# A change to a kernel

A Trainium2 kernel in raw Bass. Each change is traced through the code before it is run; then its result is given, and at the end why.

## The inputs

From the reference program:

~~~python
kernel_name = 'mk_dlrm_tower_d1_rec_r8_594f99'
~~~

The reference program's inputs, by name, type and shape:

~~~text
dense_ctx: float32 [1024, 16]
ids: int32 [1024, 39]
tbl_0: float32 [125000, 16]
tbl_1: float32 [125000, 16]
tbl_2: float32 [1000, 16]
tbl_3: float32 [1250, 16]
tbl_4: float32 [125000, 16]
tbl_5: float32 [1250, 16]
tbl_6: float32 [12500, 16]
tbl_7: float32 [1000, 16]
tbl_8: float32 [125000, 16]
tbl_9: float32 [12500, 16]
tbl_10: float32 [125000, 16]
tbl_11: float32 [1250, 16]
tbl_12: float32 [1250, 16]
tbl_13: float32 [125000, 16]
tbl_14: float32 [1000, 16]
tbl_15: float32 [12500, 16]
tbl_16: float32 [1000, 16]
tbl_17: float32 [12500, 16]
tbl_18: float32 [12500, 16]
tbl_19: float32 [1000, 16]
tbl_20: float32 [1000, 16]
tbl_21: float32 [125000, 16]
tbl_22: float32 [12500, 16]
tbl_23: float32 [125000, 16]
tbl_24: float32 [12500, 16]
tbl_25: float32 [125000, 16]
tbl_26: float32 [1000, 16]
tbl_27: float32 [125000, 16]
tbl_28: float32 [1250, 16]
tbl_29: float32 [12500, 16]
tbl_30: float32 [12500, 16]
tbl_31: float32 [1000, 16]
tbl_32: float32 [1000, 16]
tbl_33: float32 [12500, 16]
tbl_34: float32 [1250, 16]
tbl_35: float32 [125000, 16]
tbl_36: float32 [1250, 16]
tbl_37: float32 [12500, 16]
tbl_38: float32 [1250, 16]
W_top1: float32 [272, 512]
b_top1: float32 [512]
W_top2: float32 [512, 256]
b_top2: float32 [256]
W_top3: float32 [256, 1]
L0_rec_W0: float32 [128, 1521]
L0_rec_W1: float32 [128, 4992]
~~~

## The kernel

This version passes the check below.

~~~python
from contextlib import ExitStack
import concourse.bass as bass
import numpy as np
from concourse import mybir
F32 = mybir.dt.float32
F32R = mybir.dt.float32r
BF16 = mybir.dt.bfloat16
I32 = mybir.dt.int32
ALU = mybir.AluOpType
ACT = mybir.ActivationFunctionType
B, FIELDS, D, H = 1024, 39, 16, 128
HID1, HID2 = 512, 256
P = 128
BANK = 512
TILES = B // P
COLS = P * D
SHIFTS = 3
CH = SHIFTS * FIELDS
NCH = -(-(FIELDS // 2 + 1) // SHIFTS)
UNITS = 2 * NCH
HALF = COLS // 2
GRP = P // D
QUARTERS = COLS // BANK
GROUPS = BANK // P
FE = FIELDS + 1
A_AT, E_AT = 0, CH
DT = BANK * 2 // P
KT1, MT1 = 3, HID1 // P
MT2 = HID2 // P
NS, NB, NP, NX = 3, 4, 4, 2
HIGH_LEAD = 2
OWN_LAG = 2
def beside_units():
    work = [("x1t0", 0, 2 * BANK)]
    for q in range(QUARTERS):
        if q + 1 < QUARTERS:
            work += [("ecols", q + 1, P), (f"x1t{q + 1}", 0, 2 * BANK)]
        for g in range(GROUPS):
            if q == QUARTERS - 1 and g < 2:
                work.append((f"turn{g}", 0, DT * P))
            work.append((f"g{q * GROUPS + g}", 0, 4 * GRP * FE))
    work += [(f"a{q}", 0, BANK) for q in range(QUARTERS)]
    work += [("z2", f, 4 * P) for f in range(FIELDS)]
    work += [("h1", m, 4 * KT1 * P) for m in range(MT1)] + [("h2", m, 4 * MT1 * P) for m in range(MT2)]
    work += [("y", 0, 4 * MT2 * P)]
    total, at, units = sum(w for *_, w in work), 0, [[] for _ in range(UNITS)]
    for piece, n, w in work:
        units[(at + w // 2) * UNITS // total].append((piece, n))
        at += w
    return units
BESIDE = beside_units()
LAST_PIECE = {"z2": FIELDS - 1, "h1": MT1 - 1, "h2": MT2 - 1}
PREPARE = ("turn0", "turn1", "a0", "a1", "a2", "a3")
def unit_of(piece, n=0):
    return next(u for u in range(UNITS) if (piece, n) in BESIDE[u])
ECOLS0_AT = UNITS - 5
SPLIT_AT = unit_of("turn0") - 2
def scalar_uses(previous, following):
    pieces = dict.fromkeys(piece for unit in BESIDE for piece, _ in unit if piece != "ecols")
    return [x for x in pieces if (following if x in PREPARE else previous)]
FULL, FINAL = scalar_uses(True, True), scalar_uses(True, False)
assert len(PREPARE) % NS == 0 and len(FULL) % NS == 0 and len(FINAL) % NS == 0
class Step:
    def __init__(self, i, t, kind="full"):
        self.i, self.t = i, t
        self.layer0 = kind != "tail"
        self.previous = kind != "first"
        self.following = kind in ("first", "full")
        self.order = scalar_uses(self.previous, self.following)
        self.before = (len(PREPARE) if kind == "first" else
                       2 * len(PREPARE) + (TILES - 2) * len(FULL) + len(FINAL) if kind == "tail" else
                       i * (2 * len(FULL)) + (2 * len(PREPARE) + (t - 1) * len(FULL)))
    def tile(self, scale, plus):
        return self.i * (2 * scale) + (self.t * scale + plus)
    def count_before(self, use):
        order = FULL if self.layer0 else FINAL
        return self.before + (order.index(use) + 1 - len(order))
    def count(self, use):
        return self.before + (self.order.index(use) + 1)
def slot(s, u, tiles_on=0):
    return ((s.t + tiles_on) * UNITS + u) % NP
class Opening(Step):
    def __init__(self):
        super().__init__(0, -1, "first")
        self.before = 0
def steps(eng, opening, step):
    opening(Opening())
    step(Step(0, 0, "first"))
    with eng.Fori(0, TILES // 2 - 1) as j:
        step(Step(j, 1))
        step(Step(j + 1, 0))
    step(Step(TILES // 2 - 1, 1, "final"))
    step(Step(TILES // 2, 0, "tail"))
def cin_tower(nc, ids, tables, dense_t, w0_ij, w0_ji, w1_t, w_top1, w_top2, w_top3, b_top1, b_top2,
              pick, ident_bf, ident_f, own_rows, out):
    with ExitStack() as ctx:
        def sb(name, shape, dt=F32):
            return ctx.enter_context(nc.sbuf_tensor(name, shape, dt))
        def psum(name, shape):
            return ctx.enter_context(nc.psum_tensor(name, shape, F32))
        def sem(name):
            return ctx.enter_context(nc.semaphore(name))
        pick_sb = sb("pick_sb", [CH, CH + FE], BF16)
        idb = sb("idb", [P, P], BF16)
        idf = sb("idf", [P, P])
        own = sb("own", [P, GRP])
        w0h = sb("w0h", [CH, NCH, H], F32R)
        w0l = sb("w0l", [CH, NCH, H], F32R)
        w1_sb = sb("w1_sb", [H, FIELDS, H])
        wt1 = sb("wt1", [P, KT1, HID1])
        wt2 = sb("wt2", [P, MT1, HID2])
        wt3 = sb("wt3", [P, MT2, P])
        bt1 = sb("bt1", [P, MT1])
        bt2 = sb("bt2", [P, MT2])
        dense_sb = sb("dense_sb", [P, B])
        idx = [sb(f"idx{t}", [P, FIELDS], I32) for t in range(2)]
        emb = [sb(f"emb{t}", [P, FIELDS, D]) for t in range(2)]
        rest = sb("rest", [P, FIELDS, D])
        parts = sb("parts", [P, D, 3, FIELDS], BF16)
        emb_t = [sb(f"emb_t{t}", [CH, P, D], BF16) for t in range(2)]
        opa = [sb(f"opa{t}", [CH, COLS]) for t in range(2)]
        opb = [sb(f"opb{n}", [CH, HALF]) for n in range(NB)]
        prod = [sb(f"prod{n}", [CH, HALF]) for n in range(NP)]
        prod_h = [sb(f"prod_h{n}", [CH, HALF], F32R) for n in range(NP)]
        prod_l = [sb(f"prod_l{n}", [CH, HALF], F32R) for n in range(NP)]
        x1 = sb("x1", [H, COLS])
        x1t = [sb(f"x1t{n}", [P, GROUPS, H]) for n in range(2)]
        ediag = [sb(f"ediag{n}", [P, GROUPS, GRP, FE]) for n in range(2)]
        g_sb = sb("g_sb", [H, FE, P])
        z2 = sb("z2", [H, P])
        h1 = sb("h1", [P, MT1, P])
        h2 = sb("h2", [P, MT2, P])
        y = sb("y", [1, B])
        w0_raw = [prod[n][:, 0:NCH * H].rearrange("p (c h) -> p c h", c=NCH) for n in range(2)]
        w0s = x1[0:CH, 0:NCH * H].rearrange("p (c h) -> p c h", c=NCH)
        x1_ps = psum("x1_ps", [P, COLS])
        s_ps = [psum(f"s_ps{n}", [P, BANK]) for n in range(NS)]
        ecol_ps = psum("ecol_ps", [P, BANK])
        loads = sem("loads")
        pads_ready = sem("pads_ready")
        w0_sum = sem("w0_sum")
        w0_high = sem("w0_high")
        w0_ready = sem("w0_ready")
        idx_ready = [sem(f"idx_ready{t}") for t in range(2)]
        tile_begun = sem("tile_begun")
        gathered = [sem(f"gathered{t}") for t in range(2)]
        part0_ready = sem("part0_ready")
        rest_ready = sem("rest_ready")
        part1_ready = sem("part1_ready")
        part2_ready = sem("part2_ready")
        s_full = sem("s_full")
        s_drained = sem("s_drained")
        a_ready = sem("a_ready")
        b_ready = [sem(f"b_ready{n}") for n in range(NB)]
        multiplied = sem("multiplied")
        high_ready = sem("high_ready")
        low_ready = sem("low_ready")
        unit_done = sem("unit_done")
        x1_ready = sem("x1_ready")
        ecol_full = sem("ecol_full")
        ediag_ready = sem("ediag_ready")
        y_stored = sem("y_stored")
        LOADS = [(pick_sb[:, :], pick.bitcast(BF16)), (idb[:, :], ident_bf.bitcast(BF16)),
                 (w0_raw[0], w0_ij), (w0_raw[1], w0_ji),
                 (idf[:, :], ident_f), (own[:, :], own_rows), (w1_sb[:, :, :], w1_t),
                 (wt2[:, :, :], w_top2.rearrange("(k p) n -> p k n", p=P)),
                 (wt3[:, :, :], w_top3.rearrange("(k p) n -> p k n", p=P)),
                 (bt1[:, :], b_top1), (bt2[:, :], b_top2),
                 (wt1[:, 0:2, :], w_top1[0:2 * P].rearrange("(k p) n -> p k n", p=P)),
                 (wt1[0:D, 2, :], w_top1[2 * P:2 * P + D]), (dense_sb[0:D, :], dense_t)]
        PADDED = 2
        block = ctx.enter_context(nc.Block())
        @block.sync
        def _(sp):
            def opening(_):
                for n, (dst, src) in enumerate(LOADS):
                    if n == len(LOADS) - PADDED:
                        sp.wait_ge(pads_ready, 2)
                    sp.dma_start(dst, src).then_inc(loads, 16)
            def step(s):
                if not s.layer0:
                    return
                for u in range(UNITS):
                    c, half = divmod(u, 2)
                    slot = (s.t * UNITS + u) % NB
                    cols = slice(half * HALF, (half + 1) * HALF)
                    if u == 0:
                        sp.wait_ge(a_ready, s.tile(1, 1))
                    sp.wait_ge(multiplied, s.tile(UNITS, u + 1))
                    for k in range(SHIFTS):
                        shift = SHIFTS * c + k
                        sp.dma_start(opb[slot][k * FIELDS:(k + 1) * FIELDS, :],
                                     opa[s.t][shift:shift + FIELDS, cols]).then_inc(b_ready[slot], 16)
            steps(sp, opening, step)
            tail = Step(TILES // 2, 0, "tail")
            sp.wait_ge(s_drained, tail.count("y") + NS)
            sp.dma_start(out, y[:, :]).then_inc(y_stored, 16)
            sp.wait_ge(y_stored, 16)
        @block.gpsimd
        def _(pool):
            nc.gpsimd.dma_start(idx[0][:, :], ids[0]).then_inc(idx_ready[0], 16)
            with pool.Fori(0, TILES // 2) as j:
                for t in range(2):
                    pool.wait_ge(idx_ready[t], j * 16 + 16)
                    pool.wait_ge(rest_ready, j * 2 + (t + 1))
                    pool.sem_inc(tile_begun, 1)
                    for f in range(FIELDS):
                        nc.gpsimd.indirect_dma_start(emb[t][:, f, :], None, tables[f],
                                                     bass.IndirectOffsetOnAxis(idx[t][:, f:f + 1], 0)
                                                     ).then_inc(gathered[t], 16)
                        if f == FIELDS // 2:
                            pool.wait_ge(rest_ready, j * 2 + (t + 2))
                            pool.sem_inc(tile_begun, 1)
                            nc.gpsimd.dma_start(idx[1 - t][:, :], ids[bass.ds(j * 2 + (t + 1), 1)].rearrange(
                                "a p f -> (a p) f")).then_inc(idx_ready[1 - t], 16)
            pool.wait_ge(idx_ready[0], (TILES // 2 + 1) * 16)
        @block.tensor
        def _(pe):
            def ring(s, use):
                pe.wait_ge(s_drained, s.count(use))
                return s_ps[s.order.index(use) % NS]
            def await_drained(s, use):
                pe.wait_ge(s_drained, s.count(use) + NS)
            def turn(s, half):
                bank = ring(s, f"turn{half}")[:, :].bitcast(BF16)
                if half == 0:
                    for part in (part0_ready, part1_ready, part2_ready):
                        pe.wait_ge(part, s.tile(1, 2))
                for d in range(DT):
                    mm = nc.tensor.transpose(bank[0:CH, d * P:(d + 1) * P],
                                             parts[:, half * DT + d, :, :].rearrange("p a f -> p (a f)"), idb[:, :])
                mm.then_inc(s_full, 1)
            def quarter(t, q):
                return emb_t[t][:, :, :].rearrange("p b d -> p (b d)")[:, q * BANK:(q + 1) * BANK]
            def operand_a(s, q):
                if q == 0:
                    await_drained(s, "turn1")
                nc.tensor.matmul(ring(s, f"a{q}")[0:CH, :], pick_sb[:, A_AT:A_AT + CH], quarter(1 - s.t if s.t >= 0 else 0, q),
                                 start=True, stop=True).then_inc(s_full, 1)
            def unit(s, u):
                c, half = divmod(u, 2)
                pe.wait_ge(low_ready, s.tile(UNITS, u + 1))
                if c == 0:
                    pe.wait_ge(x1_ready, s.tile(NX, half + 1))
                n = slot(s, u)
                passes = ((w0h, prod_h[n]), (w0h, prod_l[n]), (w0l, prod_h[n]))
                for k, (w, x) in enumerate(passes):
                    for q in range(2):
                        mm = nc.tensor.matmul(x1_ps[:, half * HALF + q * BANK:half * HALF + (q + 1) * BANK],
                                              w[:, c, :], x[:, q * BANK:(q + 1) * BANK],
                                              start=(c == 0 and k == 0),
                                              stop=(c == NCH - 1 and k == len(passes) - 1))
                mm.then_inc(unit_done, 1)
            def ecols(s, q):
                t = s.t if q == 0 else 1 - s.t
                pe.wait_ge(ediag_ready, s.tile(QUARTERS, (q or QUARTERS) - QUARTERS + 1))
                for g in range(GROUPS):
                    mm = nc.tensor.matmul(ecol_ps[:, g * FE:(g + 1) * FE], quarter(t, q)[:, g * P:(g + 1) * P],
                                          pick_sb[:, E_AT:E_AT + FE], start=True, stop=True)
                mm.then_inc(ecol_full, 1)
            def x1_turn(s, q):
                pe.wait_ge(x1_ready, s.tile(NX, q // 2 + 1))
                bank = ring(s, f"x1t{q}")
                for g in range(GROUPS):
                    at = (q * GROUPS + g) * P
                    mm = nc.tensor.transpose(bank[:, g * P:(g + 1) * P], x1[:, at:at + P], idf[:, :])
                mm.then_inc(s_full, 1)
            def interact(s, n):
                q, g = divmod(n, GROUPS)
                if g == 0:
                    await_drained(s, f"x1t{q}")
                    pe.wait_ge(ediag_ready, s.tile(QUARTERS, q - QUARTERS + 2))
                nc.tensor.matmul(ring(s, f"g{n}")[:, 0:GRP * FE], x1t[q % 2][:, g, :],
                                 ediag[q % 2][:, g, :, :].rearrange("p b f -> p (b f)"),
                                 start=True, stop=True).then_inc(s_full, 1)
            def layer1(s, f):
                if f == 0:
                    await_drained(s, f"g{QUARTERS * GROUPS - 1}")
                    ring(s, "z2")
                mm = nc.tensor.matmul(s_ps[s.order.index("z2") % NS][:, 0:P], w1_sb[:, f, :], g_sb[:, f, :],
                                      start=(f == 0), stop=(f == FIELDS - 1))
                if f == FIELDS - 1:
                    mm.then_inc(s_full, 1)
            def dense_layer(s, use, needs, w, rows, m, outs):
                if m == 0:
                    await_drained(s, needs)
                    ring(s, use)
                for k, x in enumerate(rows):
                    mm = nc.tensor.matmul(s_ps[s.order.index(use) % NS][:, m * P:(m + 1) * P],
                                          w[:, k, m * P:(m + 1) * P], x,
                                          start=(k == 0), stop=(k == len(rows) - 1))
                if m == outs - 1:
                    mm.then_inc(s_full, 1)
            def beside(s, u):
                for piece, n in BESIDE[u]:
                    if not (s.following if piece in PREPARE else s.previous):
                        continue
                    if piece == "ecols":
                        ecols(s, n)
                    elif piece == "z2":
                        layer1(s, n)
                    elif piece == "h1":
                        dense_layer(s, "h1", "z2", wt1, (g_sb[:, FIELDS, :], z2[:, :],
                                                         dense_sb[:, bass.ds(s.tile(P, -P), P)]), n, MT1)
                    elif piece == "h2":
                        dense_layer(s, "h2", "h1", wt2, [h1[:, k, :] for k in range(MT1)], n, MT2)
                    elif piece == "y":
                        dense_layer(s, "y", "h2", wt3, [h2[:, k, :] for k in range(MT2)], n, 1)
                    elif piece.startswith("x1t"):
                        x1_turn(s, int(piece[3:]))
                    elif piece.startswith("turn"):
                        turn(s, int(piece[4:]))
                    elif piece.startswith("a"):
                        operand_a(s, int(piece[1:]))
                    elif piece.startswith("g"):
                        interact(s, int(piece[1:]))
            def opening(s):
                pe.sem_inc(unit_done, NP)
                pe.wait_ge(loads, 16 * len(LOADS))
                turn(s, 0)
                turn(s, 1)
                for q in range(QUARTERS):
                    operand_a(s, q)
                pe.wait_ge(w0_ready, 1)
            def step(s):
                for u in range(UNITS):
                    if s.layer0:
                        unit(s, u)
                    beside(s, u)
                    if s.layer0 and u == ECOLS0_AT:
                        ecols(s, 0)
            steps(pe, opening, step)
        @block.scalar
        def _(act):
            def full(s, use):
                act.wait_ge(s_full, s.count(use))
                return s_ps[s.order.index(use) % NS]
            def split(s, n):
                t = 1 - s.t if s.t >= 0 else 0
                if n == 0:
                    whole = s.i + s.t if s.t >= 0 else 0
                    act.wait_ge(gathered[t], whole * (16 * FIELDS) + 16 * FIELDS)
                else:
                    act.wait_ge(rest_ready, s.tile(1, 2 + 2))
                nc.scalar.copy(parts[:, :, n, :], (emb[t] if n == 0 else rest)[:, :, :].rearrange("p f d -> p d f")
                               ).then_inc((part0_ready, part1_ready)[n], 1)
            def turned(s, half):
                t = 1 - s.t if s.t >= 0 else 0
                bank = full(s, f"turn{half}")
                nc.scalar.copy(emb_t[t][:, :, half * DT:(half + 1) * DT].rearrange("p b d -> p d b"),
                               bank[:, :].bitcast(BF16)[0:CH, :].rearrange("p (d b) -> p d b", d=DT)
                               ).then_inc(s_drained, 1)
            def operand_a(s, q):
                t = 1 - s.t if s.t >= 0 else 0
                nc.scalar.copy(opa[t][:, q * BANK:(q + 1) * BANK], full(s, f"a{q}")[0:CH, :]).then_inc(s_drained, 1)
                if q == QUARTERS - 1:
                    act.drain().then_inc(a_ready, 1)
            def high(s, u, tiles_on=0):
                act.wait_ge(multiplied, s.tile(UNITS, tiles_on * UNITS + u + 1 + NB))
                act.wait_ge(unit_done, s.tile(UNITS, tiles_on * UNITS + u + 1))
                n = slot(s, u, tiles_on)
                nc.scalar.copy(prod_h[n][:, :], prod[n][:, :]).then_inc(high_ready, 1)
            def x1_out(s, half):
                act.wait_ge(unit_done, s.tile(UNITS, UNITS - 1 + half + NP))
                cols = slice(half * HALF, (half + 1) * HALF)
                nc.scalar.copy(x1[:, cols], x1_ps[:, cols]).then_inc(x1_ready, 1)
            def g_out(s, n):
                nc.scalar.copy(g_sb[:, :, n * GRP:(n + 1) * GRP].rearrange("p f b -> p b f"),
                               full(s, f"g{n}")[:, 0:GRP * FE].rearrange("p (b f) -> p b f", b=GRP)
                               ).then_inc(s_drained, 1)
            def relu(s, use, dst, bias, outs):
                bank = full(s, use)
                for m in range(outs):
                    a = nc.scalar.activation(dst[:, m, :], bank[:, m * P:(m + 1) * P], ACT.Relu, bias=bias[:, m:m + 1])
                a.then_inc(s_drained, 1)
            def beside(s, u):
                for use in s.order:
                    if unit_of(use, LAST_PIECE.get(use, 0)) != u:
                        continue
                    if use.startswith("x1t"):
                        q = int(use[3:])
                        nc.scalar.copy(x1t[q % 2][:, :, :].rearrange("p g h -> p (g h)"), full(s, use)[:, :]
                                       ).then_inc(s_drained, 1)
                    elif use.startswith("g"):
                        g_out(s, int(use[1:]))
                    elif use.startswith("turn"):
                        turned(s, int(use[4:]))
                    elif use.startswith("a"):
                        operand_a(s, int(use[1:]))
                    elif use == "z2":
                        nc.scalar.copy(z2[:, :], full(s, use)[:, 0:P]).then_inc(s_drained, 1)
                    elif use == "h1":
                        relu(s, use, h1, bt1, MT1)
                    elif use == "h2":
                        relu(s, use, h2, bt2, MT2)
                    elif use == "y":
                        nc.scalar.copy(y[:, bass.ds(s.tile(P, -P), P)], full(s, use)[0:1, 0:P]).then_inc(s_drained, 1)
            def opening(s):
                act.sem_inc(s_drained, NS)
                act.sem_inc(x1_ready, NX)
                split(s, 0)
                split(s, 1)
                act.wait_ge(w0_sum, 1)
                nc.scalar.copy(w0h[:, :, :], w0s).then_inc(w0_high, 1)
                for half in range(2):
                    turned(s, half)
                for q in range(QUARTERS):
                    operand_a(s, q)
                for u in range(HIGH_LEAD):
                    high(s, u, 1)
            def step(s):
                for u in range(UNITS):
                    if s.layer0 and u + HIGH_LEAD < UNITS:
                        high(s, u + HIGH_LEAD)
                    elif s.layer0 and s.following:
                        high(s, u + HIGH_LEAD - UNITS, 1)
                    if s.following and u == SPLIT_AT:
                        split(s, 0)
                    if s.following and u == SPLIT_AT + 1:
                        split(s, 1)
                    beside(s, u)
                    if s.layer0 and u >= UNITS - 2:
                        x1_out(s, u - (UNITS - 2))
            steps(act, opening, step)
        @block.vector
        def _(dve):
            def split(s, n):
                if n == 0:
                    t = 1 - s.t if s.t >= 0 else 0
                    dve.wait_ge(part0_ready, s.tile(1, 2))
                    nc.vector.tensor_tensor(rest[:, :, :], emb[t][:, :, :],
                                            parts[:, :, 0, :].rearrange("p d f -> p f d"),
                                            ALU.subtract).then_inc(rest_ready, 1)
                else:
                    dve.wait_ge(part1_ready, s.tile(1, 2))
                    nc.vector.tensor_tensor(parts[:, :, 2, :], rest[:, :, :].rearrange("p f d -> p d f"),
                                            parts[:, :, 1, :], ALU.subtract).then_inc(part2_ready, 1)
            def multiply(s, u):
                half, n = u % 2, s.t * UNITS + u
                if s.previous or u >= NP:
                    dve.wait_ge(low_ready, s.tile(UNITS, u + 1 - NP))
                dve.wait_ge(b_ready[n % NB], s.i * (2 * UNITS // NB * 16 * SHIFTS) + (n // NB + 1) * 16 * SHIFTS)
                nc.vector.tensor_tensor(prod[n % NP][:, :], opa[s.t][:, half * HALF:(half + 1) * HALF],
                                        opb[n % NB][:, :], ALU.mult).then_inc(multiplied, 1)
            def low(s, u, tiles_on=0):
                at = tiles_on * UNITS + u
                dve.wait_ge(unit_done, s.tile(UNITS, at + 1))
                dve.wait_ge(high_ready, s.tile(UNITS, at + 1))
                n = slot(s, u, tiles_on)
                nc.vector.tensor_tensor(prod_l[n][:, :], prod[n][:, :], prod_h[n][:, :].bitcast(F32),
                                        ALU.subtract).then_inc(low_ready, 1)
            def own_blocks(s, q):
                dve.wait_ge(s_drained, (s.count(f"x1t{q}") if q >= 2 else
                                        s.count_before(f"g{QUARTERS * GROUPS - 1}")) + NS)
                dve.wait_ge(ecol_full, s.tile(QUARTERS, q - QUARTERS + 1))
                shape = [P, GROUPS, GRP, FIELDS]
                cols = ecol_ps[:, 0:GROUPS * FE].rearrange("p (g f) -> p g f", g=GROUPS)[:, :, 0:FIELDS]
                nc.vector.tensor_tensor(ediag[q % 2][:, :, :, 0:FIELDS], cols.unsqueeze(2).to_broadcast(shape),
                                        own[:, :].unsqueeze(1).unsqueeze(3).to_broadcast(shape),
                                        ALU.mult).then_inc(ediag_ready, 1)
            def opening(s):
                dve.sem_inc(multiplied, NB)
                dve.sem_inc(rest_ready, 2)
                dve.sem_inc(ediag_ready, 1)
                nc.vector.memset(wt1[:, KT1 - 1, :], 0.0).then_inc(pads_ready, 1)
                nc.vector.memset(dense_sb[:, :], 0.0).then_inc(pads_ready, 1)
                dve.wait_ge(loads, 16 * len(LOADS))
                nc.vector.tensor_tensor(w0s, w0_raw[0], w0_raw[1], ALU.add).then_inc(w0_sum, 1)
                for n in range(2):
                    nc.vector.tensor_copy(ediag[n][:, :, :, FIELDS],
                                          own[:, :].unsqueeze(1).to_broadcast([P, GROUPS, GRP]))
                split(s, 0)
                split(s, 1)
                dve.wait_ge(w0_high, 1)
                nc.vector.tensor_tensor(w0l[:, :, :], w0s, w0h[:, :, :].bitcast(F32),
                                        ALU.subtract).then_inc(w0_ready, 1)
            def step(s):
                for u in range(UNITS):
                    if s.layer0:
                        multiply(s, u)
                    if u:
                        if s.layer0:
                            low(s, u - 1)
                    elif s.previous:
                        low(s, UNITS - 1, -1)
                    for q in range(QUARTERS):
                        if s.previous and u == (unit_of("ecols", q) + OWN_LAG if q else 0):
                            own_blocks(s, q)
                    if s.following and u == SPLIT_AT + HIGH_LEAD:
                        split(s, 0)
                    if s.following and u == SPLIT_AT + HIGH_LEAD + 1:
                        split(s, 1)
            steps(dve, opening, step)
def _constants():
    one = 0x3F80
    part_field = np.arange(CH) % FIELDS
    wanted = [np.arange(CH) % FIELDS, np.arange(FE)]
    pick = np.where(part_field[:, None] == np.concatenate(wanted)[None, :], one, 0).astype(np.uint16)
    own_rows = (np.arange(P)[:, None] // D == np.arange(GRP)[None, :]).astype(np.float32)
    return {"pick": pick, "ident_bf": np.where(np.eye(P) == 1, one, 0).astype(np.uint16),
            "ident_f": np.eye(P, dtype=np.float32), "own_rows": own_rows}
def _pair_weights(w0):
    w = w0.reshape(H, FIELDS, FIELDS)
    ij = np.zeros((CH, NCH, H), w0.dtype)
    ji = np.zeros((CH, NCH, H), w0.dtype)
    i = np.arange(FIELDS)
    for t in range(NCH):
        for k in range(SHIFTS):
            s = SHIFTS * t + k
            rows = slice(k * FIELDS, (k + 1) * FIELDS)
            j = (i + s) % FIELDS
            ij[rows, t] = w[:, i, j].T
            if 0 < s < FIELDS // 2:
                ji[rows, t] = w[:, j, i].T
    return ij, ji
def kernel(**inputs):
    import concourse.bacc as bacc
    from concourse.bass_utils import run_bass_kernel_spmd
    a = {k: np.ascontiguousarray(v) for k, v in inputs.items()}
    arrays = {"ids": np.pad(a["ids"], ((0, P), (0, 0))).reshape(TILES + 1, P, FIELDS)}
    arrays |= {f"tbl_{f}": a[f"tbl_{f}"] for f in range(FIELDS)}
    arrays["dense_t"] = np.ascontiguousarray(a["dense_ctx"].T)
    arrays["w0_ij"], arrays["w0_ji"] = _pair_weights(a["L0_rec_W0"])
    arrays["w1_t"] = np.ascontiguousarray(a["L0_rec_W1"].reshape(H, H, FIELDS).transpose(1, 2, 0))
    arrays |= {"w_top1": a["W_top1"], "w_top2": a["W_top2"], "w_top3": np.pad(a["W_top3"], ((0, 0), (0, P - 1))),
               "b_top1": np.ascontiguousarray(a["b_top1"].reshape(MT1, P).T),
               "b_top2": np.ascontiguousarray(a["b_top2"].reshape(MT2, P).T)}
    arrays |= _constants()
    nc = bacc.Bacc("TRN2", target_bir_lowering=False, num_devices=1)
    ap = {k: nc.dram_tensor(k, v.shape, mybir.dt.from_np(v.dtype), kind="ExternalInput").ap()
          for k, v in arrays.items()}
    out = nc.dram_tensor("score", (1, B), F32, kind="ExternalOutput").ap()
    tables = [ap.pop(f"tbl_{f}") for f in range(FIELDS)]
    cin_tower(nc, tables=tables, out=out, **ap)
    r = run_bass_kernel_spmd(nc, [arrays], core_ids=[0])
    return r.results[0]["score"].reshape(B, 1)
~~~

## The check

Each version is built for the chip and then run in the instruction-level simulator with its race detector on. The run must end, and the outputs must be finite and agree with the reference within bounds. A version can fail by a data race, a semaphore race, a deadlock, NaN or inf, wrong values, a read of memory that it has not written, or a refusal by the build. The simulator fills memory that was never written with NaN and refuses most reads of bytes that still belong to an earlier tile.

## Change 1, to the kernel above

~~~diff
--- before.py
+++ after.py
@@ -29,34 +29,39 @@
 MT2 = HID2 // P
 NS, NB, NP, NX = 3, 4, 4, 2
 HIGH_LEAD = 2
-OWN_LAG = 2
+OWN_LAG = 3
+TURN_AFTER, A_AFTER = 8, 20
+AFTER_A_UNIT = {"g0": "x1t0", "h1a": "z2", "h2": "h1b", "y": "h2"}
 def beside_units():
     work = [("x1t0", 0, 2 * BANK)]
     for q in range(QUARTERS):
         if q + 1 < QUARTERS:
             work += [("ecols", q + 1, P), (f"x1t{q + 1}", 0, 2 * BANK)]
-        for g in range(GROUPS):
-            if q == QUARTERS - 1 and g < 2:
-                work.append((f"turn{g}", 0, DT * P))
-            work.append((f"g{q * GROUPS + g}", 0, 4 * GRP * FE))
-    work += [(f"a{q}", 0, BANK) for q in range(QUARTERS)]
-    work += [("z2", f, 4 * P) for f in range(FIELDS)]
-    work += [("h1", m, 4 * KT1 * P) for m in range(MT1)] + [("h2", m, 4 * MT1 * P) for m in range(MT2)]
-    work += [("y", 0, 4 * MT2 * P)]
-    total, at, units = sum(w for *_, w in work), 0, [[] for _ in range(UNITS)]
+        work += [(f"g{q * GROUPS + g}", 0, 4 * GRP * FE) for g in range(GROUPS)]
+    for f in range(FIELDS):
+        work.append(("z2", f, 4 * P))
+        if f == TURN_AFTER:
+            work += [(f"turn{n}", 0, DT * P) for n in range(2)]
+        if f == A_AFTER:
+            work += [(f"a{q}", 0, BANK) for q in range(QUARTERS)]
+    work += [("ecols", 0, P)]
+    work += [(h, m, 4 * KT1 * P) for h in ("h1a", "h1b") for m in range(MT1 // 2)]
+    work += [("h2", m, 4 * MT1 * P) for m in range(MT2)] + [("y", 0, 4 * MT2 * P)]
+    total, at, least, units = sum(w for *_, w in work), 0, {}, [[] for _ in range(UNITS)]
     for piece, n, w in work:
-        units[(at + w // 2) * UNITS // total].append((piece, n))
+        u = max((at + w // 2) * (UNITS - 1) // total, least.get(AFTER_A_UNIT.get(piece), -1) + 1)
+        units[u].append((piece, n))
+        least[piece] = u
         at += w
     return units
 BESIDE = beside_units()
-LAST_PIECE = {"z2": FIELDS - 1, "h1": MT1 - 1, "h2": MT2 - 1}
+FIRST_TURN, FIRST_A = 9, 10
+LAST_PIECE = {"h1a": MT1 // 2 - 1, "h1b": MT1 // 2 - 1, "h2": MT2 - 1}
 PREPARE = ("turn0", "turn1", "a0", "a1", "a2", "a3")
 def unit_of(piece, n=0):
     return next(u for u in range(UNITS) if (piece, n) in BESIDE[u])
-ECOLS0_AT = UNITS - 5
-SPLIT_AT = unit_of("turn0") - 2
 def scalar_uses(previous, following):
-    pieces = dict.fromkeys(piece for unit in BESIDE for piece, _ in unit if piece != "ecols")
+    pieces = dict.fromkeys(piece for unit in BESIDE for piece, _ in unit if piece not in ("ecols", "z2"))
     return [x for x in pieces if (following if x in PREPARE else previous)]
 FULL, FINAL = scalar_uses(True, True), scalar_uses(True, False)
 assert len(PREPARE) % NS == 0 and len(FULL) % NS == 0 and len(FINAL) % NS == 0
@@ -72,6 +77,14 @@
                        i * (2 * len(FULL)) + (2 * len(PREPARE) + (t - 1) * len(FULL)))
     def tile(self, scale, plus):
         return self.i * (2 * scale) + (self.t * scale + plus)
+    def beside(self, u):
+        if not self.previous:
+            return ([("turn0", 0), ("turn1", 0)] * (u == FIRST_TURN) + [(f"a{q}", 0) for q in range(QUARTERS)] *
+                    (u == FIRST_A) + [("ecols", 0)] * (u == unit_of("ecols")))
+        return [(piece, n) for piece, n in BESIDE[u]
+                if (self.following if piece in PREPARE else self.layer0 if (piece, n) == ("ecols", 0) else True)]
+    def split_at(self):
+        return (unit_of("turn0") if self.previous else FIRST_TURN) - 3
     def count_before(self, use):
         order = FULL if self.layer0 else FINAL
         return self.before + (order.index(use) + 1 - len(order))
@@ -135,7 +148,7 @@
         w0s = x1[0:CH, 0:NCH * H].rearrange("p (c h) -> p c h", c=NCH)
         x1_ps = psum("x1_ps", [P, COLS])
         s_ps = [psum(f"s_ps{n}", [P, BANK]) for n in range(NS)]
-        ecol_ps = psum("ecol_ps", [P, BANK])
+        misc_ps = psum("misc_ps", [P, BANK])
         loads = sem("loads")
         pads_ready = sem("pads_ready")
         w0_sum = sem("w0_sum")
@@ -159,6 +172,8 @@
         x1_ready = sem("x1_ready")
         ecol_full = sem("ecol_full")
         ediag_ready = sem("ediag_ready")
+        z2_full = sem("z2_full")
+        z2_ready = sem("z2_ready")
         y_stored = sem("y_stored")
         LOADS = [(pick_sb[:, :], pick.bitcast(BF16)), (idb[:, :], ident_bf.bitcast(BF16)),
                  (w0_raw[0], w0_ij), (w0_raw[1], w0_ji),
@@ -254,8 +269,10 @@
             def ecols(s, q):
                 t = s.t if q == 0 else 1 - s.t
                 pe.wait_ge(ediag_ready, s.tile(QUARTERS, (q or QUARTERS) - QUARTERS + 1))
+                if q == 0 and s.previous:
+                    pe.wait_ge(z2_ready, s.tile(1, 0))
                 for g in range(GROUPS):
-                    mm = nc.tensor.matmul(ecol_ps[:, g * FE:(g + 1) * FE], quarter(t, q)[:, g * P:(g + 1) * P],
+                    mm = nc.tensor.matmul(misc_ps[:, g * FE:(g + 1) * FE], quarter(t, q)[:, g * P:(g + 1) * P],
                                           pick_sb[:, E_AT:E_AT + FE], start=True, stop=True)
                 mm.then_inc(ecol_full, 1)
             def x1_turn(s, q):
@@ -276,36 +293,39 @@
             def layer1(s, f):
                 if f == 0:
                     await_drained(s, f"g{QUARTERS * GROUPS - 1}")
-                    ring(s, "z2")
-                mm = nc.tensor.matmul(s_ps[s.order.index("z2") % NS][:, 0:P], w1_sb[:, f, :], g_sb[:, f, :],
+                    pe.wait_ge(ediag_ready, s.tile(QUARTERS, 1))
+                mm = nc.tensor.matmul(misc_ps[:, 0:P], w1_sb[:, f, :], g_sb[:, f, :],
                                       start=(f == 0), stop=(f == FIELDS - 1))
                 if f == FIELDS - 1:
-                    mm.then_inc(s_full, 1)
-            def dense_layer(s, use, needs, w, rows, m, outs):
+                    mm.then_inc(z2_full, 1)
+            def dense_layer(s, use, w, rows, m, outs, first=0):
                 if m == 0:
-                    await_drained(s, needs)
                     ring(s, use)
+                at = (first + m) * P
                 for k, x in enumerate(rows):
-                    mm = nc.tensor.matmul(s_ps[s.order.index(use) % NS][:, m * P:(m + 1) * P],
-                                          w[:, k, m * P:(m + 1) * P], x,
+                    mm = nc.tensor.matmul(s_ps[s.order.index(use) % NS][:, m * P:(m + 1) * P], w[:, k, at:at + P], x,
                                           start=(k == 0), stop=(k == len(rows) - 1))
                 if m == outs - 1:
                     mm.then_inc(s_full, 1)
             def beside(s, u):
-                for piece, n in BESIDE[u]:
-                    if not (s.following if piece in PREPARE else s.previous):
-                        continue
+                for piece, n in s.beside(u):
                     if piece == "ecols":
                         ecols(s, n)
                     elif piece == "z2":
                         layer1(s, n)
-                    elif piece == "h1":
-                        dense_layer(s, "h1", "z2", wt1, (g_sb[:, FIELDS, :], z2[:, :],
-                                                         dense_sb[:, bass.ds(s.tile(P, -P), P)]), n, MT1)
+                    elif piece in ("h1a", "h1b"):
+                        if (piece, n) == ("h1a", 0):
+                            pe.wait_ge(z2_ready, s.tile(1, 0))
+                        dense_layer(s, piece, wt1, (g_sb[:, FIELDS, :], z2[:, :],
+                                                    dense_sb[:, bass.ds(s.tile(P, -P), P)]), n, MT1 // 2,
+                                    MT1 // 2 * (piece == "h1b"))
                     elif piece == "h2":
-                        dense_layer(s, "h2", "h1", wt2, [h1[:, k, :] for k in range(MT1)], n, MT2)
+                        if n == 0:
+                            await_drained(s, "h1b")
+                        dense_layer(s, "h2", wt2, [h1[:, k, :] for k in range(MT1)], n, MT2)
                     elif piece == "y":
-                        dense_layer(s, "y", "h2", wt3, [h2[:, k, :] for k in range(MT2)], n, 1)
+                        await_drained(s, "h2")
+                        dense_layer(s, "y", wt3, [h2[:, k, :] for k in range(MT2)], n, 1)
                     elif piece.startswith("x1t"):
                         x1_turn(s, int(piece[3:]))
                     elif piece.startswith("turn"):
@@ -327,8 +347,6 @@
                     if s.layer0:
                         unit(s, u)
                     beside(s, u)
-                    if s.layer0 and u == ECOLS0_AT:
-                        ecols(s, 0)
             steps(pe, opening, step)
         @block.scalar
         def _(act):
@@ -368,14 +386,18 @@
                 nc.scalar.copy(g_sb[:, :, n * GRP:(n + 1) * GRP].rearrange("p f b -> p b f"),
                                full(s, f"g{n}")[:, 0:GRP * FE].rearrange("p (b f) -> p b f", b=GRP)
                                ).then_inc(s_drained, 1)
-            def relu(s, use, dst, bias, outs):
+            def relu(s, use, dst, bias, outs, first=0):
                 bank = full(s, use)
                 for m in range(outs):
-                    a = nc.scalar.activation(dst[:, m, :], bank[:, m * P:(m + 1) * P], ACT.Relu, bias=bias[:, m:m + 1])
+                    a = nc.scalar.activation(dst[:, first + m, :], bank[:, m * P:(m + 1) * P], ACT.Relu,
+                                             bias=bias[:, first + m:first + m + 1])
                 a.then_inc(s_drained, 1)
             def beside(s, u):
-                for use in s.order:
-                    if unit_of(use, LAST_PIECE.get(use, 0)) != u:
+                for use, n in s.beside(u):
+                    if use == "z2" and n == FIELDS - 1:
+                        act.wait_ge(z2_full, s.tile(1, 0))
+                        nc.scalar.copy(z2[:, :], misc_ps[:, 0:P]).then_inc(z2_ready, 1)
+                    if use not in s.order or n != LAST_PIECE.get(use, 0):
                         continue
                     if use.startswith("x1t"):
                         q = int(use[3:])
@@ -387,10 +409,10 @@
                         turned(s, int(use[4:]))
                     elif use.startswith("a"):
                         operand_a(s, int(use[1:]))
-                    elif use == "z2":
-                        nc.scalar.copy(z2[:, :], full(s, use)[:, 0:P]).then_inc(s_drained, 1)
-                    elif use == "h1":
-                        relu(s, use, h1, bt1, MT1)
+                    elif use == "h1a":
+                        relu(s, use, h1, bt1, MT1 // 2)
+                    elif use == "h1b":
+                        relu(s, use, h1, bt1, MT1 // 2, MT1 // 2)
                     elif use == "h2":
                         relu(s, use, h2, bt2, MT2)
                     elif use == "y":
@@ -414,9 +436,9 @@
                         high(s, u + HIGH_LEAD)
                     elif s.layer0 and s.following:
                         high(s, u + HIGH_LEAD - UNITS, 1)
-                    if s.following and u == SPLIT_AT:
+                    if s.following and u == s.split_at():
                         split(s, 0)
-                    if s.following and u == SPLIT_AT + 1:
+                    if s.following and u == s.split_at() + 1:
                         split(s, 1)
                     beside(s, u)
                     if s.layer0 and u >= UNITS - 2:
@@ -454,7 +476,7 @@
                                         s.count_before(f"g{QUARTERS * GROUPS - 1}")) + NS)
                 dve.wait_ge(ecol_full, s.tile(QUARTERS, q - QUARTERS + 1))
                 shape = [P, GROUPS, GRP, FIELDS]
-                cols = ecol_ps[:, 0:GROUPS * FE].rearrange("p (g f) -> p g f", g=GROUPS)[:, :, 0:FIELDS]
+                cols = misc_ps[:, 0:GROUPS * FE].rearrange("p (g f) -> p g f", g=GROUPS)[:, :, 0:FIELDS]
                 nc.vector.tensor_tensor(ediag[q % 2][:, :, :, 0:FIELDS], cols.unsqueeze(2).to_broadcast(shape),
                                         own[:, :].unsqueeze(1).unsqueeze(3).to_broadcast(shape),
                                         ALU.mult).then_inc(ediag_ready, 1)
@@ -484,11 +506,11 @@
                     elif s.previous:
                         low(s, UNITS - 1, -1)
                     for q in range(QUARTERS):
-                        if s.previous and u == (unit_of("ecols", q) + OWN_LAG if q else 0):
+                        if s.previous and u == (unit_of("ecols", q) + OWN_LAG) % UNITS:
                             own_blocks(s, q)
-                    if s.following and u == SPLIT_AT + HIGH_LEAD:
+                    if s.following and u == s.split_at() + HIGH_LEAD:
                         split(s, 0)
-                    if s.following and u == SPLIT_AT + HIGH_LEAD + 1:
+                    if s.following and u == s.split_at() + HIGH_LEAD + 1:
                         split(s, 1)
             steps(dve, opening, step)
 def _constants():
~~~

### Trace

1. The hunks in order.
 - `OWN_LAG` goes from 2 to 3, and `AFTER_A_UNIT` is new. `beside_units` is rebuilt: turns and a's move inside z2, `ecols 0` becomes a piece, h1 splits in two, and the scale is `UNITS - 1`.
 - `FIRST_TURN, FIRST_A = 9, 10` are new. `ECOLS0_AT` and `SPLIT_AT` go, and z2 leaves the s_ps ring.
 - `Step.beside` and `split_at` are new.
 - `ecol_ps` becomes `misc_ps`, shared with z2. Semaphores `z2_full` and `z2_ready` are added.
 - PE: `ecols(0)` waits z2_ready, z2 lands in misc_ps, dense waits are rearranged, and the explicit `ecols(s, 0)` goes.
 - ACT: walks `s.beside(u)`, copies z2 from misc_ps, and runs relu in halves.
 - DVE: own_blocks runs at `(unit_of("ecols", q) + OWN_LAG) % UNITS`, and the splits use `split_at`.

2. Constants: NCH = 7, UNITS = 14, QUARTERS = GROUPS = 4, GRP = 8, FE = 40. Weights: x1t 4×1024 = 4096; ecols 4×128 = 512; g 16×1280 = 20480; z2 39×512 = 19968; turns 2048; a 2048; h1a and h1b 4×1536 = 6144; h2 4096; y 1024. The total is 60416.

3. First pieces, u = mid×13 // 60416.
 - x1t0 mid 512 gives 0, ecols 1 mid 1088 gives 0, x1t1 mid 1664 gives 0.
 - g0 mid 2816 gives 0, raised to 1 by `"g0": "x1t0"`.
 - g1 mid 4096 gives 53248 // 60416 = 0. It has no entry, so `least.get(None, -1) + 1` is 0 and g1 stays in unit 0.
 - Unit 0 is therefore x1t0, ecols 1, x1t1, g1, with g0 in unit 1. This is taken up in step 8.

4. Last pieces.
 - The tail from `ecols 0` on weighs 128+6144+4096+1024 = 11392, so `ecols 0` starts at 49024 with mid 49088. 49088×13 = 638144, and 638144 // 60416 = 10 (11 would need 664576).
 - The last z2 mid is 48768, giving 10. h1a and h1b are in 11, h2 in 12, y in 13.
 - So `unit_of("ecols", 0)` is 10.

5. Ring lengths: PREPARE has 6. FULL has 4+16+6+h1a, h1b, h2, y = 30. FINAL has 24. All divide by NS = 3, so the assertion holds. PE and ACT derive the ring order from the same `BESIDE`, so the slot numbers agree.

6. First step, Step(0,0,"first"): does it get through?
 - `split_at` is 6. ACT runs split 0 at unit 6 and split 1 at 7. DVE runs them at 8 and 9.
 - ACT's split 1 waits `rest_ready` for 4: 2 seeded, 1 from the opening, 1 from DVE unit 8. DVE unit 8 needs part0_ready from ACT unit 6, whose preceding `high` of unit 8 needs only multiply 8. DVE issues that before its split.
 - ACT unit 7 first runs `high` for 9, needing multiply 9, which DVE reaches after split 0. DVE's split 1 at unit 9 follows that multiply. No cycle arises here.
 - Turns at 9 and a's at 10 follow in the same order on PE and ACT.
 - PE's `ecols(0)` at unit 10 waits `ediag_ready` for `tile(4, 1)` = 1, met by `dve.sem_inc(ediag_ready, 1)`. The z2_ready wait is skipped because `s.previous` is false. ecol_full becomes 1.

7. Next, who consumes that ecols 0?
 - DVE's placement is `u == (unit_of("ecols", q) + OWN_LAG) % UNITS`. For q = 0 it is (10+3) % 14 = 13, not a wrapped 0. It is also guarded by `s.previous`.
 - In the first step the guard is false, so no own_blocks runs and ediag_ready stays at 1 when Step(0,1) starts.
 - Before the change the expression was 0 for q = 0, so own_blocks(0) ran at unit 0 of Step(0,1) and raised ediag_ready to 2.
 - Step(0,1) on PE, unit 0: unit(0), then x1t0, then ecols(1), whose wait is `ediag_ready` ≥ `tile(4, 1-4+1)` = 4−2 = 2. The count is 1.
 - Can DVE supply the missing one? In Step(0,1) its first own_blocks is q = 1 at unit (0+3) % 14 = 3. That waits `ecol_full` ≥ `tile(4, 1-4+1)` = 2.
 - ecol_full is 1, and its second increment is the one at the end of PE's ecols(1), which is blocked. DVE reaches q = 0 only at unit 13, behind the blocked q = 1 wait in program order.
 - Is another increment of ediag_ready present? Only the seed and the `.then_inc(ediag_ready, 1)` in own_blocks. For ecol_full, only ecols on PE.
 - PE waits for DVE's own_blocks and DVE waits for PE's ecols(1). The cycle closes whatever the timing.

8. The g1 suspicion from step 3: interact waits for x1t0 to be drained only `if g == 0`.
 - g1 in unit 0 precedes g0, and `ring(s, "g1")` asks only for count before+3, which the seed of 3 already covers up to the previous tile's drains. So g1 would read `x1t[0]` with nothing ordering it behind ACT's copy of x1t0.
 - ediag is covered, since ecols(1) asks for the same `tile(4, -2)`.
 - This is a genuine unordered read. However, in unit 0 g1 stands after ecols(1), which never passes in Step(0,1), the first step that interacts. PE never issues it.

9. Remaining places, briefly.
 - misc_ps: PE's z2 start waits ediag_ready ≥ `tile(4, 1)`, meant to follow own_blocks(3) reading the bank. ACT's copy waits z2_full, and the next ecols(0) and h1a wait z2_ready. The PSUM page of the Trainium skill warns that two engines on one bank and quadrant collide; these waits would separate them.
 - The z2 group is closed before ecols(0) starts its own groups in that bank, since (z2, 38) comes earlier in unit 10.
 - PSUM banks: 4 for x1_ps, 3 for s_ps, 1 for misc_ps, eight as before.
 - h1b's slice `at = (first + m) * P` stays within HID1, and the bias columns run to 4.

10. Weighing: the g1 read is a real race, but it lies behind a wait that cannot be met. The ediag_ready/ecol_full cycle at Step(0,1) is certain on every schedule, and nothing in the opening or the first step shows an earlier fault. The forecast is a hang: PE at ecols(1) with ediag_ready at 1 against 2, DVE at own_blocks(1) with ecol_full at 1 against 2.

Verdict before the run: it deadlocks (chance of passing: 2 in 100).

### Result

The version deadlocked.

~~~text
DeadlockException: Deadlock detected!
simulate(): machine quiescent with 15 timeline(s) still parked — deadlock:
  Core 0: PE waits for DVE, DVE waits for PE.
  The program has branches, so an instruction said to be still to come may never run.
  Core 0: PE is stuck at I-858 (Matmult, kernel.py:275): ediag_ready (Sem127) is 1 and must be >= 2. DVE I-2913 (TensorTensor, kernel.py:480) would add 1, but DVE is stuck at it; 15 more instructions would add to it.
  Core 0: DVE is stuck at I-2913 (TensorTensor, kernel.py:480): ecol_full (Sem126) is 1 and must be >= 2. PE I-861 (Matmult, kernel.py:275) would add 1, but comes 3 instructions after I-858, where PE is stuck; 14 more instructions would add to it.
  Core 0: ACT is stuck at I-2164 (TensorCopy, kernel.py:404): s_full (Sem114) is 13 and must be >= 14. PE I-852 (Matmult, 
~~~

## Trying a fix

Step 7 found this: PE holds at line 275 with `ediag_ready` 1 against 2, DVE at line 480 with `ecol_full` 1 against 2. `own_blocks(s, 0)` must return to unit 0, where its counts fit. Step 8's hidden `g1` race needs units that never decrease.

~~~diff
--- before.py
+++ after.py
@@ -50,5 +50,5 @@
     total, at, least, units = sum(w for *_, w in work), 0, {}, [[] for _ in range(UNITS)]
     for piece, n, w in work:
-        u = max((at + w // 2) * (UNITS - 1) // total, least.get(AFTER_A_UNIT.get(piece), -1) + 1)
+        u = max((at + w // 2) * (UNITS - 1) // total, least.get(AFTER_A_UNIT.get(piece), -1) + 1, *least.values())
         units[u].append((piece, n))
         least[piece] = u
@@ -507,5 +507,5 @@
                         low(s, UNITS - 1, -1)
                     for q in range(QUARTERS):
-                        if s.previous and u == (unit_of("ecols", q) + OWN_LAG) % UNITS:
+                        if s.previous and u == (unit_of("ecols", q) + OWN_LAG if q else 0):
                             own_blocks(s, q)
                     if s.following and u == s.split_at() + HIGH_LEAD:
~~~

At unit 0 of Step(0,1), DVE finds `ecol_full` at 1 and raises `ediag_ready` to 2, so `ecols(1)` passes. `g1` moves to unit 1 behind `g0`; no other piece moves. `own_blocks` 1 to 3 run at units 3, 4 and 5, and their waits need only PE and ACT work of earlier or equal units. The risk is a fault in the shared `misc_ps` bank or the loop counts that the hang hid; the waits traced there close. Chance of passing: 88 in 100.

The patched version passed the check.

The run confirms that the two edits together end the hang with outputs in bounds, in the simulator only, as the patched version was not run on a chip. The `u == (... if q else 0)` line cures the cycle without an added wait; it gives up the modulo placement of `q = 0` but keeps the shared bank and split h1. The `*least.values()` edit was not tested alone, so its cure of the `g1` race rests on the code.

## Why change 1 failed

The deciding rule is that each engine takes its own waits in program order, so a block whose increment another engine needs must not stand behind a wait that only that engine, once it has the increment, can meet. It comes from the code and the message. The literal 0 for `q = 0` protected these lines before the change. A chip would hang too: the Trainium skill's page on hangs names unsatisfiable semaphore waits as a cause.

The trace in hindsight. Step 6 is loose in one clause: ACT's `high` of unit 8 does not need "only multiply 8", since it also waits for `unit_done` ≥ 9, which the seed of 4 and units 0 to 4 supply without a cycle. Step 7 decided the case and holds. The recount agrees with steps 2 to 4: total 60416, `ecols 0` in unit 10, `g1` in unit 0.

The race in step 8 never ran in the failing version, since PE stops at `ecols(1)` ahead of `g1`. By the code it is real: `g1` asks for before + 3 drains, and the drain of `x1t0` is one more. In the patched version the maximum over `least.values()` puts `g1` in unit 1 behind `g0`, whose `await_drained` then covers both.

The first result settles that PE and DVE get through the first step, as step 6 argued, and the pass of the patched version agrees with step 9 on `misc_ps`.

To carry over. When a software-pipelined consumer is moved by a modulo of its producer's slot, compute the slot and check that it really wraps into the step where the guard lets it run. Then check its order against the other consumers that share its counting semaphores.
